# A change to a kernel

A Trainium2 kernel in raw Bass for eight cores. Each change is traced through the code before it is run; then its result is given, and at the end why.

## The inputs

The reference program's inputs, by name, type and shape, before any split over the cores:

~~~text
L0_attn_x: float32 [4, 1024, 128]
L0_attn_Wq: float32 [128, 128]
L0_attn_Wk: float32 [128, 128]
L0_attn_Wv: float32 [128, 128]
L0_attn_Wo: float32 [128, 128]
L0_attn_bo: float32 [128]
L0_attn_rel_emb: float32 [17]
L0_ffn_W_in: float32 [128, 128]
L0_ffn_b_in: float32 [128]
L0_ffn_W_gate: float32 [128, 8]
L0_ffn_b_gate: float32 [8]
L0_ffn_W1: float32 [8, 128, 512]
L0_ffn_b1: float32 [8, 512]
L0_ffn_W2: float32 [8, 512, 128]
L0_ffn_b2: float32 [8, 128]
L0_ffn_W_out: float32 [128, 128]
L0_ffn_b_out: float32 [128]
~~~

## The kernel

This version passes the check below. Parts that the changes do not touch are left out, as marked.

~~~python
from contextlib import ExitStack
from itertools import islice
import concourse.bass as bass
from concourse import mybir
F32 = mybir.dt.float32
BF16 = mybir.dt.bfloat16
I32 = mybir.dt.int32
ALU = mybir.AluOpType
ACT = mybir.ActivationFunctionType
AXX = mybir.AxisListType.X
P = 128
CORES = 8
BATCH = 4
SEQ = 1024
TILES = SEQ // P
QS = TILES // 2
CHUNK = 512
TPC = CHUNK // P
EXPERTS = 8
HID = 512
HT = HID // P
PIECES = 4
EPP = EXPERTS // PIECES
LOW_ROWS = 32
PAIR = LOW_ROWS + EXPERTS
HEADS = 16
HD = 8
CLIP = 16
GROUPS = HEADS // 4
BAND = 2 * P
EDGE = P - CLIP
LN_EPS = 1e-5
ROOT_GUESS = float(0x5F3759DF)
NEWTON_STEPS = 3
MASKED = -1e30
LOWEST = -3e38
SCALE = float(HD) ** -0.5
def columns(*widths):
    at, out = 0, {}
    for name, n in widths:
# ... lines 41 to 47 stand in the diff
P2, P2_ALL = columns(("bo", P), ("rel", CLIP + 1), ("wv", P),
                     ("wq", GROUPS * P), ("wk", GROUPS * P), ("wo", GROUPS * P))
def consts(padded):
    import numpy as np
    c = np.zeros((P, K1_ALL), np.float32)
    p = np.arange(P)
    r = p % 32
    c[:, K1["ident"]] = np.eye(P)
    c[p, K1["shift"].start + 160 + p] = 1.0
# ... lines 57 to 62 stand in the diff
    c[:, K1["kbias"]] = 1.0 * ((r >= 24) & (r <= 26))[:, None]
    c[:, K1["pad"]] = 1.0 if padded else 0.0
    c[:, K1["order"]] = EXPERTS - np.arange(EXPERTS)
    c[p, K1["head"].start + p // 32] = 1.0
    return c
def build(nc, x, k1, p1, p2, w1, w2, out):
    ctx = ExitStack()
    with ctx:
        def sb(name, shape, dt=F32):
            return ctx.enter_context(nc.sbuf_tensor(name, shape, dt))
        def sem(name):
            return ctx.enter_context(nc.semaphore(name))
        PS = ctx.enter_context(nc.psum_tensor("PS", [P, 8, CHUNK], F32))
        bank = [PS[:, i, :] for i in range(8)]
        X = sb("X", [P, TILES, P])
        c1, par1, par2 = sb("c1", [P, K1_ALL]), sb("par1", [P, P1_ALL]), sb("par2", [P, P2_ALL])
        ident, shift, neg, order = (c1[:, K1[n]] for n in ("ident", "shift", "neg", "order"))
        w_in, w_gate, b_in, b_gate, b1 = (par1[:, P1[n]] for n in ("w_in", "w_gate", "b_in", "b_gate", "b1"))
        w_out, b2t, b_out = (par1[:, P1[n]] for n in ("w_out", "b2t", "b_out"))
        bo, rel, wv = (par2[:, P2[n]] for n in ("bo", "rel", "wv"))
        wq, wk = par2[:, P2["wq"]], par2[:, P2["wk"]]
        wo = par2[:, P2["wo"]].rearrange("p (g n) -> p g n", g=GROUPS)
        W_PART = EXPERTS * HID
        weights = sb("weights", [P, 4, W_PART], BF16)
        w1_hi, w1_lo = (weights[:, k, :].rearrange("p (e h) -> p e h", e=EXPERTS) for k in (0, 1))
        w2_hi, w2_lo = (weights[:, k, :].rearrange("p (e t d) -> p e t d", e=EXPERTS, t=HT) for k in (2, 3))
        stage_km = sb("stage_km", [P, 2 * W_PART])
# ... lines 90 to 92 left out
        ident_bf, neg_bf = sb("ident_bf", [P, P], BF16), sb("neg_bf", [P, P], BF16)
        b2o, b2_hi, b2_lo = sb("b2o", [PAIR, P]), sb("b2_hi", [PAIR, P], BF16), sb("b2_lo", [PAIR, P], BF16)
        bn, mv = sb("bn", [P, TILES, 6]), sb("mv", [P, TILES, 2])
        rstd, var_eps, newton = sb("rstd", [P, TILES]), sb("var_eps", [P, TILES]), sb("newton", [P, TILES])
        xn = sb("xn", [P, TILES, P])
        t_hi, t_lo = sb("t_hi", [P, SEQ], BF16), sb("t_lo", [P, SEQ], BF16)
        xnT, h32 = sb("xnT", [P, 2, CHUNK]), sb("h32", [P, 2, CHUNK])
        shared = sb("shared", [P, (EXPERTS + HT) * CHUNK])
        shared_at = [0]
        def part_of_shared(*shape):
            n, names = 1, "abc"[:len(shape)]
            for d in shape:
                n *= d
            first = shared_at[0]
            shared_at[0] += n
            return shared[:, first:first + n].rearrange(f"p ({' '.join(names)}) -> p {' '.join(names)}",
                                                        **dict(zip(names, shape)))
        mid32 = part_of_shared(2, HT, CHUNK)
        mid_hi, mid_lo = sb("mid_hi", [P, 2, HT, CHUNK], BF16), sb("mid_lo", [P, 2, HT, CHUNK], BF16)
        routeT = sb("routeT", [PAIR, CHUNK], BF16)
        route_pair = sb("route_pair", [P, TILES, PAIR], BF16)
        logits, oh1, oh2, rtmp, route = (sb(n, [P, TILES, EXPERTS]) for n in ("logits", "oh1", "oh2", "rtmp", "route"))
        top1, top2, rt1, rt2 = (sb(n, [P, TILES]) for n in ("top1", "top2", "rt1", "rt2"))
        wq_sc = sb("wq_sc", [P, 2, GROUPS * P])
# ... lines 117 to 122 stand in the diff
        QF, QB = sb("QF", [P, GROUPS, CHUNK], BF16), sb("QB", [P, GROUPS, CHUNK], BF16)
        ip_hi = mid_lo[:, 0, 0:3, :]
        low_rows = sb("low_rows", [P, 2, P], BF16)
        PBUF = 3
        pr_hi = sb("pr_hi", [P, PBUF, CHUNK], BF16)
        Kfull = [sb("Kfull", [P, GROUPS, CHUNK], BF16), mid_hi[:, 0, :, :]]
        RING = 4
        shared_at[0] = 0
        T = part_of_shared(RING, 4, BAND)
        cs, turned = part_of_shared(2, CHUNK), part_of_shared(CHUNK)
        mxp = sb("mxp", [P, RING, 4, 3])
        M4 = sb("M4", [P, RING, P], BF16)
        nmax, nmr = sb("nmax", [P, RING, 4]), sb("nmr", [P, RING, 4])
        PT = sb("PT", [P, RING, 4, P])
        rec = sb("rec", [P, 4 * QS])
        ctxn = xnT[:, 1, :]
        s_x = [sem(f"x_loaded{c}") for c in range(2)]
        s_k1, s_p1, s_p2 = sem("constants_loaded"), sem("first_parameters_loaded"), sem("parameters_loaded")
        s_st1 = [sem(f"w1_staged{k}") for k in range(PIECES)]
        s_st2 = [sem(f"w2_staged{k}") for k in range(PIECES)]
        s_hi, s_lo = sem("w1_hi_ready"), sem("w1_lo_ready")
        s_fold, s_hi2, s_lo2 = sem("w2_folded"), sem("w2_hi_ready"), sem("w2_lo_ready")
        s_vc = sem("vector_chain")
        s_bf, s_blank = sem("bf16_constants_ready"), sem("blank_ready")
        s_b2full, s_b2sum, s_b2hi, s_b2 = (sem("b2_" + n) for n in ("folded", "summed", "hi_ready", "ready"))
        s_zero, s_one = sem("zeros_ready"), sem("ones_ready")
        s_scale, s_scaled, s_ahi, s_aw = (sem("attention_" + n) for n in ("scale", "scaled", "hi", "weights_ready"))
# ... lines 150 to 158 left out
        a = {s_: sem("attn_" + s_) for s_ in (
            "xn_ready", "tr_full", "hi_ready", "lo_ready", "x_biased", "pr_full", "pr_hi", "pr_done", "k_ready",
# ... lines 161 to 179 left out
        reader = {3: None, 4: None, 5: None, 6: None, 7: None}
        def wait_bank(pe, b):
            if reader[b] is not None:
                pe.wait_ge(*reader[b])
# ... lines 184 to 189 left out
        def dve_layer_norm(dve, t0, tiles, xn_ready, root_by_pool=False):
# ... lines 191 to 197 left out
            yield from gap(dve, dve.tensor_scalar(var_eps[:, ts], mv[:, ts, 1], LN_EPS, None, ALU.add))
            guess = dve.tensor_scalar(rstd[:].bitcast(I32)[:, ts], var_eps[:].bitcast(I32)[:, ts], -0.5, ROOT_GUESS,
                                      ALU.mult, ALU.add)
# ... lines 201 to 206 left out
            for _ in range(0 if root_by_pool else NEWTON_STEPS):
                yield from gap(dve, dve.scalar_tensor_tensor(out=newton[:, ts], in0=rstd[:, ts], scalar=-0.5, in1=rstd[:, ts],
                                                   op0=ALU.mult, op1=ALU.mult))
                yield from gap(dve, dve.tensor_tensor(newton[:, ts], newton[:, ts], var_eps[:, ts], ALU.mult))
                yield from gap(dve, dve.scalar_tensor_tensor(out=rstd[:, ts], in0=newton[:, ts], scalar=1.5, in1=rstd[:, ts],
                                                   op0=ALU.add, op1=ALU.mult))
            for t in range(t0, t0 + tiles):
                dve.tensor_scalar(xn[:, t, :], X[:, t, :], mv[:, t, 0:1], rstd[:, t:t + 1],
                                  ALU.subtract, ALU.mult).then_inc(xn_ready, 1)
                yield
        def pool_root(pool, t0, tiles):
            ts = slice(t0, t0 + tiles)
            pool.wait_ge(s_guess, 1)
            for step in range(NEWTON_STEPS):
                pool.tensor_tensor(newton[:, ts], rstd[:, ts], rstd[:, ts], ALU.mult).then_inc(s_root_chain, 1)
                pool.wait_ge(s_root_chain, 3 * step + 1)
                pool.tensor_tensor(newton[:, ts], newton[:, ts], var_eps[:, ts], ALU.mult).then_inc(s_root_chain, 1)
                pool.wait_ge(s_root_chain, 3 * step + 2)
                pool.tensor_scalar(newton[:, ts], newton[:, ts], -0.5, 1.5, ALU.mult, ALU.add).then_inc(s_root_chain, 1)
                pool.wait_ge(s_root_chain, 3 * step + 3)
                ins = pool.tensor_tensor(rstd[:, ts], rstd[:, ts], newton[:, ts], ALU.mult)
# ... lines 228 to 230 left out
        def pe_transpose_tiles(pe, b, t0, tiles, xn_ready, seen, tr_full):
            wait_bank(pe, b)
            for k in range(tiles):
                pe.wait_ge(xn_ready, seen + k + 1)
                ins = pe.matmul(bank[b][:, P * k:P * (k + 1)], xn[:, t0 + k, :], ident, start=(k == 0), stop=True,
                                is_transpose=True, skip_group_check=True)
            ins.then_inc(tr_full, 1)
        PIECE = EPP * HID
# ... lines 239 to 241 left out
        def act_w1_hi(act, k):
            act.wait_ge(s_st1[k], 16)
            act.activation(weights[:, 0, piece(k)], stage[:, 0, piece(k)], ACT.Identity).then_inc(s_hi, 1)
        def pool_w1_lo(pool, k):
            pool.wait_ge(s_hi, k + 1)
            for half in range(2):
                cols = slice(k * PIECE + half * PIECE // 2, k * PIECE + (half + 1) * PIECE // 2)
                ins = pool.tensor_tensor(weights[:, 1, cols], stage[:, 0, cols], weights[:, 0, cols], ALU.subtract)
# ... lines 250 to 252 left out
        def pe_fold(pe, e):
# ... lines 254 to 261 left out
            reader[b] = (s_lo2, e + 1)
        def act_fold(act, e):
            act.wait_ge(s_fold, e + 1)
            act.activation(w2_hi[:, e, :, :].rearrange("p t d -> p (t d)"), bank[fold_bank(e)], ACT.Identity,
                           scale=0.5).then_inc(s_hi2, 1)
        def dve_fold(dve, e):
            dve.wait_ge(s_hi2, e + 1)
            dve.scalar_tensor_tensor(out=w2_lo[:, e, :, :].rearrange("p t d -> p (t d)"), in0=bank[fold_bank(e)],
                                     scalar=0.5, in1=w2_hi[:, e, :, :].rearrange("p t d -> p (t d)"),
                                     op0=ALU.mult, op1=ALU.subtract).then_inc(s_lo2, 1)
        B2_BANK = 7
        def pe_fold_bias(pe):
            wait_bank(pe, B2_BANK)
            pe.matmul(bank[B2_BANK][0:PAIR, 0:P], b2t, w_out, start=True, stop=True).then_inc(s_b2full, 1)
            reader[B2_BANK] = (s_b2sum, 1)
        def act_fold_bias(act):
            act.wait_ge(s_b2sum, 1)
            act.activation(b2_hi[:], b2o[:], ACT.Identity, scale=0.5).then_inc(s_b2hi, 1)
        def dve_fold_bias(dve):
            dve.wait_ge(s_b2full, 1)
            dve.tensor_tensor(b2o[:], bank[B2_BANK][0:PAIR, 0:P], b_out[0:PAIR, :], ALU.add).then_inc(s_b2sum, 1)
        def dve_fold_bias_lo(dve):
            dve.wait_ge(s_b2hi, 1)
            dve.scalar_tensor_tensor(out=b2_lo[:], in0=b2o[:], scalar=0.5, in1=b2_hi[:],
                                     op0=ALU.mult, op1=ALU.subtract).then_inc(s_b2, 1)
# ... lines 287 to 314 left out
        def wait_part(engine, n, kind, q, k):
            column = {"hi": 2, "lo": 3}[kind]
# ... lines 317 to 319 left out
        def pe_ffn_transposes(pe, n, c):
# ... lines 321 to 323 left out
            reader[b] = (F[n]["xnT_ready"], c + 1)
        def pe_ffn_hidden(pe, n, c):
# ... lines 326 to 330 left out
            reader[b] = (F[n]["h32_ready"], c + 1)
        def pe_ffn_gate(pe, n, c):
# ... lines 333 to 339 left out
            reader[b] = (F[n]["lg_ready"], c + 1)
        def ffn_pe(pe, n):
            f, CH = F[n], len(CHUNKS[n])
            def route_rows(c):
# ... lines 344 to 352 left out
                reader[7] = (f["rT_ready"], c + 1)
            def bias_sum(c):
# ... lines 355 to 363 left out
                reader[6] = (f["b2_added"], c + 1)
            def up(c, e):
                cols, width = tokens_of(n, c), width_of(n, c)
# ... lines 367 to 371 left out
                for ht in range(HT):
# ... lines 373 to 376 left out
                    pe.matmul(bank[ht][:, 0:width], w_h, t_hi[:, cols], start=True, stop=False)
                    pe.matmul(bank[ht][:, 0:width], w_h, t_lo[:, cols], start=False, stop=False)
                    pe.matmul(bank[ht][:, 0:width], w_l, t_hi[:, cols], start=False, stop=True).then_inc(f["up_full"], 1)
            def down(c, e):
                s, q = e % 2, c * EXPERTS + e
                hi, lo = mid_of(mid_hi, n, q, 0, HT), mid_of(mid_lo, n, q, 0, HT)
# ... lines 383 to 385 left out
                for k, (first, last, _, _) in enumerate(PARTS[n]):
                    wait_part(pe, n, "hi", q, k)
                    wait_part(pe, n, "lo", q, k)
                    for ht in range(first, last):
                        for t in range(CHUNKS[n][c][1]):
                            o, cols = bank[4 + s][:, P * t:P * (t + 1)], slice(P * t, P * (t + 1))
                            m_h, m_l = hi[:, ht, cols], lo[:, ht, cols]
                            pe.matmul(o, m_h, w2_hi[:, e, ht, :], start=(ht == 0 and t == 0), stop=False,
                                      skip_group_check=True)
                            pe.matmul(o, m_h, w2_lo[:, e, ht, :], start=False, stop=False, skip_group_check=True)
                            ins = pe.matmul(o, m_l, w2_hi[:, e, ht, :], start=False, stop=(ht == HT - 1),
                                            skip_group_check=True)
                ins.then_inc(f["dn_full"], 1)
                reader[4 + s] = (f["added"], q + 1)
            if n == 1:
                pe.wait_ge(s_blank, 1)
                pe_blank(pe, BLANKS[0])
                pe.wait_ge(s_k1, 16)
                pe.wait_ge(s_p1, 16)
                pe_ffn_transposes(pe, n, 0)
                pe_ffn_hidden(pe, n, 0)
                pe_blank(pe, BLANKS[1])
                pe_fold(pe, 0)
                pe_ffn_gate(pe, n, 0)
                pe_fold(pe, 1)
                pe_fold_bias(pe)
            for c in range(CH):
                for e in range(EXPERTS):
                    up(c, e)
# ... lines 415 to 422 stand in the diff
                    if n == 1 and c == 0 and e < EXPERTS - 2:
                        pe_fold(pe, e + 2)
                    if (n, c, e) == (1, 1, 3):
                        attn_pe_input(pe, 0)
                    if (n, c, e) == (2, 0, 1):
                        pe_event(pe, "O", LAST_BLOCK)
                    if e == ROUTE_AT[n, c] + 1:
# ... lines 430 to 437 stand in the diff
                attn_pe_project(pe, BEHIND[0])
                for k in range(len(IN_PLACE)):
                    attn_pe_project_in_place(pe, k)
                for i in BEHIND[1:]:
                    attn_pe_project(pe, i)
        def act_ffn_transposed(act, n, c):
            act.wait_ge(F[n]["tr_full"], c + 1)
            act.activation(xnT[:, c, 0:width_of(n, c)], bank[INPUT_BANKS[n, c][0]][:, 0:width_of(n, c)],
                           ACT.Identity).then_inc(F[n]["xnT_ready"], 1)
        def act_ffn_hidden_hi(act, n, c):
            act.wait_ge(F[n]["h32_ready"], c + 1)
            act.activation(t_hi[:, tokens_of(n, c)], h32[:, c, 0:width_of(n, c)],
                           ACT.Identity).then_inc(F[n]["hi_ready"], 1)
        def act_route_exp(act, n, c):
            ts = tiles_of(n, c)
            act.wait_ge(F[n]["rt_d"], c + 1)
            act.activation(rt2[:, ts], rt1[:, ts], ACT.Exp).then_inc(F[n]["rt_e"], 1)
        def ffn_act(act, n):
            f, CH = F[n], len(CHUNKS[n])
            def route_copy(c):
                act.wait_ge(f["rT_full"], c + 1)
                act.activation(routeT[:, 0:width_of(n, c)], bank[7][0:PAIR, 0:width_of(n, c)],
                               ACT.Identity).then_inc(f["rT_ready"], 1)
            if n == 1:
                act.wait_ge(s_k1, 16)
                act.activation(ident_bf[:], ident, ACT.Identity)
                act.activation(neg_bf[:], neg, ACT.Identity).then_inc(s_bf, 1)
# ... lines 465 to 469 left out
            for c in range(CH):
                for e in range(EXPERTS):
# ... lines 472 to 487 left out
                    width = width_of(n, c)
                    for k, (first, last, hi_by, _) in enumerate(PARTS[n]):
                        if q >= UNIT_BUFFERS[n]:
                            wait_part(act, n, "lo", q - UNIT_BUFFERS[n], k)
                        for ht in range(first, last):
                            act.wait_ge(f["up_full"], q * HT + ht + 1)
                            act.activation(units_of(n, c, q, ht, ht + 1)[:, 0, :], bank[ht][:, 0:width], ACT.Relu,
                                           bias=b1[:, HT * e + ht:HT * e + ht + 1]).then_inc(f["mid32_ready"], 1)
                            if n == 1:
                                act.activation(mid_of(mid_hi, n, q, ht, ht + 1)[:, 0, :], bank[ht][:, 0:width], ACT.Relu,
                                               bias=b1[:, HT * e + ht:HT * e + ht + 1]).then_inc(f["hi_act"], 1)
                        if n == 2 and hi_by == "act":
                            act.wait_ge(f["mid32_ready"], q * HT + last)
                            act.activation(mid_of(mid_hi, n, q, first, last), units_of(n, c, q, first, last),
                                           ACT.Identity).then_inc(f["hi_act"], 1)
                        if (n, c, e, k) == (2, 0, 7, 0):
                            act_ffn_hidden_hi(act, n, 1)
                    if (n, c, e) == (1, 0, 0):
                        act_fold_bias(act)
                    if (n, c, e) == (2, 0, 5):
                        act_ffn_transposed(act, 2, 1)
                    if (n, c, e) == (1, 0, 0):
                        act_route_exp(act, 1, 0)
                    if (n, c, e) in ((1, 0, EXPERTS - 1), (2, 1, 1)):
                        act_route_exp(act, n, 1)
# ... lines 513 to 521 stand in the diff
                    attn_act_hi_in_place(act, k)
                for i in BEHIND[1:]:
                    attn_act_project(act, i)
        def dve_ffn_hidden(dve, n, c):
            dve.wait_ge(F[n]["h_full"], c + 1)
            dve.tensor_scalar(h32[:, c, 0:width_of(n, c)], bank[INPUT_BANKS[n, c][1]][:, 0:width_of(n, c)], b_in, None,
                              ALU.add).then_inc(F[n]["h32_ready"], 1)
        def dve_ffn_hidden_lo(dve, n, c):
            cols = tokens_of(n, c)
            dve.wait_ge(F[n]["hi_ready"], c + 1)
            dve.tensor_tensor(t_lo[:, cols], h32[:, c, 0:width_of(n, c)], t_hi[:, cols],
                              ALU.subtract).then_inc(F[n]["lo_ready"], 1)
        def dve_ffn_gate(dve, n, c):
            tiles = CHUNKS[n][c][1]
            dve.wait_ge(F[n]["lg_full"], c + 1)
            dve.tensor_tensor(logits[:, tiles_of(n, c), :],
                              bank[INPUT_BANKS[n, c][2]][:, 0:tiles * EXPERTS].rearrange("p (t e) -> p t e", t=tiles),
                              b_gate.unsqueeze(1).to_broadcast([P, tiles, EXPERTS]),
                              ALU.add).then_inc(F[n]["lg_ready"], 1)
            dve.wait_ge(F[n]["lg_ready"], c + 1)
        def largest(dve, bc, ordb, src, oh, top, tmp):
            yield from gap(dve, dve.tensor_reduce(top, src, AXX, ALU.max))
            yield from gap(dve, dve.tensor_tensor(oh, src, top.unsqueeze(2).to_broadcast(bc), ALU.is_ge))
            yield from gap(dve, dve.tensor_tensor(oh, oh, ordb, ALU.mult))
# ... lines 546 to 548 left out
        def route_weights(dve, n, c):
# ... lines 550 to 555 left out
            yield from gap(dve, dve.scalar_tensor_tensor(out=rm, in0=o1, scalar=LOWEST, in1=lg,
                                                         op0=ALU.mult, op1=ALU.add))
# ... lines 558 to 561 left out
            yield from gap(dve, dve.tensor_scalar(t1, r2, 1.0, None, ALU.add))
            yield from gap(dve, dve.reciprocal(t2, t1))
            yield from gap(dve, dve.tensor_tensor(r2, r2, t2, ALU.mult))
            dve.tensor_tensor(o1, o1, t2.unsqueeze(2).to_broadcast(bc), ALU.mult)
            yield from gap(dve, dve.tensor_tensor(o2, o2, r2.unsqueeze(2).to_broadcast(bc), ALU.mult))
            yield from gap(dve, dve.tensor_tensor(rte, o1, o2, ALU.add))
# ... lines 568 to 572 left out
        def ffn_dve(dve, n):
            f, CH = F[n], len(CHUNKS[n])
            def parts(c, e, between, n_between):
# ... lines 576 to 578 left out
                for k, (first, last, hi_by, lo_by) in enumerate(PARTS[n]):
                    hi, lo = mid_of(mid_hi, n, q, first, last), mid_of(mid_lo, n, q, first, last)
                    units = units_of(n, c, q, first, last)
                    if hi_by == "dve":
                        dve.wait_ge(f["mid32_ready"], q * HT + last)
                        dve.tensor_copy(hi, units).then_inc(f["hi_dve"], 1)
                        advance(between, n_between)
                    if lo_by == "dve":
                        wait_part(dve, n, "hi", q, k)
                        dve.tensor_tensor(lo, units, hi, ALU.subtract).then_inc(f["lo_dve"], 1)
                        advance(between, n_between)
            def add(c, e):
# ... lines 591 to 594 left out
                for k in range(tiles):
                    ins = dve.scalar_tensor_tensor(out=X[:, t0 + k, :], in0=bank[4 + e % 2][:, P * k:P * (k + 1)],
                                                   scalar=route[:, t0 + k, e:e + 1], in1=X[:, t0 + k, :],
                                                   op0=ALU.mult, op1=ALU.add)
                ins.then_inc(f["added"], 1)
            def add_bias(c, e):
# ... lines 601 to 604 left out
                dve.tensor_tensor(Xc, bank[6][:, 0:P * tiles].rearrange("p (t d) -> p t d", t=tiles), Xc,
                                  ALU.add).then_inc(f["b2_added"], 1)
# ... lines 607 to 617 left out
            for c in range(CH):
                for e in range(EXPERTS):
# ... lines 620 to 647 left out
                            dve.wait_ge(a["x_added"], LAST_BLOCK + 1)
                            norm = dve_layer_norm(dve, *CHUNKS[2][1], F[2]["xn_ready"], root_by_pool=True)
                            small = islice(norm, 4)
                        if (c, e) == (0, 4):
                            small = norm
                        if (c, e) == (0, 7):
                            dve_ffn_hidden_lo(dve, 2, 1)
                        if (c, e) == (1, 0):
                            dve_ffn_gate(dve, 2, 1)
                            small = route_weights(dve, 2, 1)
                        pace = 2
                        if (c, e) == (0, 0):
                            dve_event(dve, "ND", LAST_BLOCK)
                    if n == 1 and c == 0 and e < EXPERTS - 1:
                        dve_fold(dve, e + 1)
                    parts(c, e, small, pace)
                    if (n, c, e) == (1, 0, 0):
                        dve_fold_bias_lo(dve)
                    if (n, c, e) in ((1, 0, 1), (1, 0, 3), (1, 1, 0), (1, 1, 2), (1, 1, 7), (2, 0, 4), (2, 1, 2)):
                        finish(small)
                    if (n, c, e) == (2, 0, 1):
                        dve_event(dve, "OD", LAST_BLOCK)
                    if (n, c, e) == (2, 0, 6):
                        dve_ffn_hidden(dve, 2, 1)
# ... lines 672 to 686 stand in the diff
            f, CH = F[n], len(CHUNKS[n])
            if n == 1:
                for k in range(PIECES):
                    pool_w1_lo(pool, k)
                for step in range(4):
                    pool_attention_weights(pool, step)
                for part in range(2):
                    attn_pool_keys(pool, KEYS[0], 2 * part, 2 * part + 2)
        def dve_band(dve):
            dve.wait_ge(s_p2, 16)
            yield from gap(dve, dve.tensor_scalar(rel_diff[:], rel[:, 0:CLIP], rel[:, CLIP:CLIP + 1], None,
                                                  ALU.subtract))
            yield from gap(dve, dve.memset(A[:], 0.0))
            for dist in range(CLIP):
                yield from gap(dve, dve.scalar_tensor_tensor(out=A[:, EDGE:], in0=shift[:, 144 + dist:144 + dist + P + CLIP],
                                                             scalar=rel_diff[:, dist:dist + 1], in1=A[:, EDGE:],
                                                             op0=ALU.mult, op1=ALU.add))
            yield from gap(dve, dve.tensor_scalar(A[:], A[:], rel[:, CLIP:CLIP + 1], None, ALU.add))
            dve.tensor_scalar(msk[:], neg, 0.0, None, ALU.is_lt)
            yield from gap(dve, dve.tensor_scalar(m2[:], A[:, P:], -1.0, 1.0, ALU.mult, ALU.add))
            yield from gap(dve, dve.tensor_tensor(m2[:], m2[:], msk[:], ALU.mult))
            yield from gap(dve, dve.tensor_tensor(A[:, P:], A[:, P:], m2[:], ALU.add))
            dve.tensor_copy(A0[:, P:], A[:, P:])
            yield from gap(dve, dve.tensor_scalar(keep[:], c1[:, K1["pad"]], -1.0, 1.0, ALU.mult, ALU.add))
            yield from gap(dve, dve.tensor_scalar(A0[:, 0:P], A[:, 0:P], keep[:], c1[:, K1["pad"]],
                                                  ALU.mult, ALU.add))
        def attention_weight(i):
            return (wq_sc[:, 0, :], wq_sc[:, 1, :], wk)[i]
        def wa_flat(w, i):
            return w[:, i, :, :].rearrange("p g c -> p (g c)")
        def act_attention_weights(act, step):
            if step == 0:
# ... lines 719 to 724 stand in the diff
                act.activation(wq_sc[:, 0, :], wq, ACT.Identity, scale=sq_far[:]).then_inc(s_scaled, 1)
            elif step == 1:
                act.wait_ge(s_scaled, 1)
                act.activation(wa_flat(wa_hi, 0), attention_weight(0), ACT.Identity)
                act.activation(wa_flat(wa_hi, 1), attention_weight(1), ACT.Identity)
            else:
                act.activation(wa_flat(wa_hi, 2), attention_weight(2), ACT.Identity)
                act.activation(wv_hi[:], wv, ACT.Identity).then_inc(s_ahi, 1)
        def pool_attention_weights(pool, step):
            if step == 0:
                pool.wait_ge(s_ahi, 1)
            if step < 3:
                pool.tensor_tensor(wa_flat(wa_lo, step), attention_weight(step), wa_flat(wa_hi, step), ALU.subtract)
            else:
                pool.tensor_tensor(wv_lo[:], wv, wv_hi[:], ALU.subtract).then_inc(s_aw, 1)
        FAR, NEAR, KEY_EVEN, KEY_ODD = range(4)
# ... lines 741 to 753 stand in the diff
        def attn_pe_input(pe, chunk):
            b = ATTN_INPUT_BANK[chunk]
            pe_transpose_tiles(pe, b, TPC * chunk, TPC, a["xn_ready"], TPC * chunk, a["tr_full"])
            reader[b] = (a["lo_ready"], chunk + 1)
        def attn_act_input(act, chunk):
            act.wait_ge(a["tr_full"], chunk + 1)
            act.activation(t_hi[:, CHUNK * chunk:CHUNK * (chunk + 1)], bank[ATTN_INPUT_BANK[chunk]],
                           ACT.Identity).then_inc(a["hi_ready"], 1)
        def attn_dve_input(dve, chunk):
            cols = slice(CHUNK * chunk, CHUNK * (chunk + 1))
            dve.wait_ge(a["hi_ready"], chunk + 1)
            dve.tensor_tensor(t_lo[:, cols], bank[ATTN_INPUT_BANK[chunk]], t_hi[:, cols],
# ... lines 766 to 774 stand in the diff
                pe.wait_ge(s_aw, 1)
            wait_bank(pe, b)
            pe.matmul(bank[b], wa_hi[:, w, g, :], t_hi[:, cols], start=True, stop=False)
# ... lines 778 to 785 stand in the diff
            pe.matmul(bank[k], wa_hi[:, w, LOWERED, :], t_hi[:, 0:CHUNK], start=True, stop=False)
            pe.matmul(bank[k], wa_lo[:, w, LOWERED, :], t_hi[:, 0:CHUNK], start=False, stop=False)
            pe.matmul(bank[k], wa_hi[:, w, LOWERED, :], t_lo[:, 0:CHUNK], start=False,
                      stop=True).then_inc(a["ip_full"], 1)
        def attn_act_hi_in_place(act, k):
            act.wait_ge(a["ip_full"], k + 1)
            bias = c1[:, K1["kbias" if IN_PLACE[k][0] == KEY_ODD else "qbias"]]
            act.activation(ip_hi[:, k, :], bank[k], ACT.Identity, bias=bias).then_inc(a["ip_hi"], 1)
        def attn_pe_lower_in_place(pe, k):
            pe.wait_ge(a["ip_hi"], k + 1)
            rows = low_rows[:, int(IN_PLACE[k][0] == KEY_ODD), :]
            pe.matmul(bank[k], rows, ip_hi[:, k, :], start=False, stop=True,
                      skip_group_check=True).then_inc(a["ip_low"], 1)
        def attn_act_in_place(act, k):
            act.wait_ge(a["ip_low"], k + 1)
            dst = (Kfull[0], QF, QB)[k][:, LOWERED, :]
            act.activation(dst, bank[k], ACT.Identity).then_inc(a["ip_done"], 1)
        def attn_act_project(act, i):
# ... lines 804 to 821 stand in the diff
            if what == KEY_EVEN:
                lo = P
                dve.scalar_tensor_tensor(out=keys_full(i)[:, 0:P], in0=hi[:, 0:P], scalar=c1[:, K1["klo0"]],
                                         in1=src[:, 0:P], op0=ALU.mult, op1=ALU.add)
            dve.scalar_tensor_tensor(out=keys_full(i)[:, lo:], in0=hi[:, lo:], scalar=c1[:, K1["klo"]],
                                     in1=src[:, lo:], op0=ALU.mult, op1=ALU.add).then_inc(a["pr_done"], 1)
        def key_place(what, g, j):
            return KM[:, g, j, :].rearrange("p (s two k) -> p s two k", two=2, k=P)[:, :, int(what == KEY_ODD), :]
        def attn_pool_keys(pool, i, first=0, last=4):
            if i == KEYS[0]:
                pool.wait_ge(s_lo, PIECES)
                pool.wait_ge(s_lo2, EXPERTS)
            pool.wait_ge(a["pr_done"], i + 1)
            for j in range(first, last):
                head = c1[:, K1["head"].start + j:K1["head"].start + j + 1]
                ins = pool.tensor_tensor(key_place(*PROJ[i], j), keys_full(i).rearrange("p (s k) -> p s k", k=P),
                                         head.unsqueeze(2).to_broadcast([P, QS, P]), ALU.mult)
            if last == 4:
                ins.then_inc(a["k_ready"], 1)
        def attn_pool_keys_in_place(pool):
            pool.wait_ge(a["ip_done"], 1)
            pool.wait_ge(a["k_first"], 1)
            for j in range(4):
                head = c1[:, K1["head"].start + j:K1["head"].start + j + 1]
                ins = pool.tensor_tensor(key_place(KEY_ODD, LOWERED, j),
                                         Kfull[0][:, LOWERED, :].rearrange("p (s k) -> p s k", k=P),
                                         head.unsqueeze(2).to_broadcast([P, QS, P]), ALU.mult)
            ins.then_inc(a["k_ready"], 1)
        def attn_act_keys(act, i, ready, first=0, last=4):
            act.wait_ge(a["pr_done"], i + 1)
            for j in range(first, last):
                head = c1[:, K1["head"].start + j:K1["head"].start + j + 1]
                ins = act.activation(key_place(*PROJ[i], j), keys_full(i).rearrange("p (s k) -> p s k", k=P), ACT.Identity,
                                     scale=head)
            if last == 4:
                ins.then_inc(ready, 1)
        def attn_dve_keys(dve, i):
            dve.wait_ge(s_lo, PIECES)
            dve.wait_ge(s_lo2, EXPERTS)
            dve.wait_ge(a["pr_done"], i + 1)
            for j in range(4):
                head = c1[:, K1["head"].start + j:K1["head"].start + j + 1]
                ins = dve.tensor_scalar(key_place(*PROJ[i], j), keys_full(i).rearrange("p (s k) -> p s k", k=P),
                                        head, None, ALU.mult)
# ... lines 866 to 868 left out
        def attn_pe_values(pe, r):
            wait_bank(pe, value_bank(r))
            for k in range(TPC):
# ... lines 872 to 875 left out
                ins = pe.matmul(o, t_lo[:, tok], wv_hi[:], start=False, stop=True, skip_group_check=True)
            ins.then_inc(a["v_full"], 1)
            reader[value_bank(r)] = (a["v_ready"], r + 1)
        def attn_act_values(act, r):
# ... lines 880 to 882 left out
            act.activation(vaug[:, TPC * r:TPC * (r + 1), :, 0:HD].rearrange("p t h d -> p (t h) d"),
                           bank[value_bank(r)].rearrange("p (th d) -> p th d", d=HD), ACT.Identity).then_inc(a["v_ready"], 1)
# ... lines 885 to 990 left out
        def pe_event(pe, kind, i):
            if kind == "B":
# ... lines 993 to 998 left out
                if t % 2 == 0 and 2 * t < len(STAGES) and n == 0 and u == 0:
                    pe.wait_ge(a["pr_done"], EVEN + g + 1)
# ... lines 1001 to 1008 left out
                for j in (2 * u, 2 * u + 1):
# ... lines 1010 to 1012 left out
                    if far:
                        ins = pe.matmul(bank[j][:, 0:far], QF[:, g, qs], KM[:, g, j, k0:k1_],
                                        start=not band, stop=True, skip_group_check=True)
                    if band:
                        ins = pe.matmul(bank[j][:, far:far + BAND], QB[:, g, qs], KM[:, g, j, k1_:k1_ + BAND],
                                        start=False, stop=True, skip_group_check=True)
                ins.then_inc(b_full[u], 1)
                for k in range(BLANKS_BEHIND.get(i, 0)):
# ... lines 1021 to 1023 left out
            elif kind == "MP":
# ... lines 1025 to 1030 left out
                pe.matmul(bank[7][:, 0:P], ident_bf[:], QF[:, g, P * s:P * (s + 1)], start=True, stop=False,
# ... lines 1032 to 1034 left out
                reader[7] = (a["mt_done"], n)
            elif kind == "S":
# ... lines 1037 to 1044 left out
                for j in range(4):
                    o = slice(P * j, P * (j + 1))
                    if kt >= 2 * s:
                        ins = pe.matmul(bk[:, o], T[:, t % RING, j, P * (kt - 2 * s):P * (kt - 2 * s + 1)], ident,
                                        start=(j == 0), stop=True, is_transpose=True, skip_group_check=True)
                    else:
                        ins = pe.matmul(bk[:, o], KM[:, g, j, P * kt:P * (kt + 1)], QF[:, g, P * s:P * (s + 1)],
                                        start=(j == 0), stop=True, skip_group_check=True)
                ins.then_inc(a["s_full"], 1)
                reader[4 + i % 2] = (a["exp_done"], i + 1)
            elif kind == "PV":
# ... lines 1056 to 1069 left out
                reader[6] = (a["cs_ready"], t // QS + 1)
            elif kind == "O":
# ... lines 1072 to 1079 left out
                reader[b] = (a["x_added"], i + 1)
# ... lines 1081 to 1086 left out
        def act_event(act, kind, i):
# ... lines 1088 to 1093 left out
            elif kind == "MA":
# ... lines 1095 to 1098 left out
                act.activation(QF[:, g, P * s:P * (s + 1)], bank[7][:, 0:P], ACT.Identity).then_inc(a["mt_done"], 1)
            elif kind == "CS":
# ... lines 1101 to 1103 left out
                act.activation(cs[:, i % 2, :], bank[6], ACT.Identity).then_inc(a["cs_ready"], 1)
# ... lines 1105 to 1112 left out
        def pool_event(pool, kind, i):
            if kind == "M":
# ... lines 1115 to 1120 left out
                if STAGES[i][1]:
# ... lines 1122 to 1126 left out
                    pool.tensor_tensor(nmr[:, r, :], m4v[:, :, 24], m4v[:, :, 25], ALU.add).then_inc(a["nm_ready"], 1)
                    pool.wait_ge(a["nm_ready"], n)
                pool.tensor_tensor(T[:, r, :, :], T[:, r, :, :],
                                   lowest[:, r, :].unsqueeze(2).to_broadcast([P, 4, BAND]),
                                   ALU.add).then_inc(a["td_ready"], 1)
                if i < 4:
                    attn_pool_keys(pool, KEYS[-1], i, i + 1)
                if i == 4:
                    pool.wait_ge(a["xn_ready"], TPC)
                    pool.tensor_tensor(X[:, 0:QS, :], X[:, 0:QS, :], bo.unsqueeze(1).to_broadcast([P, QS, P]),
                                       ALU.add).then_inc(a["x_biased"], 1)
        first_route = route_weights(nc.vector, 2, 0)
        first_norm = dve_layer_norm(nc.vector, *CHUNKS[2][0], F[2]["xn_ready"])
        def normalise(dve, i):
# ... lines 1141 to 1143 left out
            yield from gap(dve, dve.reciprocal(rec[:], blocks[:, :, HD]))
            yield from gap(dve, dve.tensor_tensor(blocks[:, :, 0:HD], blocks[:, :, 0:HD],
                                                  rec[:].unsqueeze(2).to_broadcast([P, 4 * QS, HD]), ALU.mult))
# ... lines 1147 to 1149 left out
        def dve_event(dve, kind, i):
            if kind == "R":
# ... lines 1152 to 1168 left out
                for j in (2 * u, 2 * u + 1):
                    ins = dve.tensor_tensor_reduce(out=T[:, r, j, :], in0=bank[j][:, far:far + BAND], in1=a_[:],
                                                   scale=1.0, scalar=LOWEST, op0=ALU.mult, op1=ALU.max,
                                                   accum_out=mxp[:, r, j, 2:3])
                ins.then_inc(b_free[u], 1)
            elif kind == "M":
# ... lines 1175 to 1181 left out
                if i == 0:
                    for late in range(LATE, len(PROJ)):
                        attn_dve_project(dve, late)
            elif kind == "ND":
                finish(normalise(dve, i))
            elif kind == "OD":
# ... lines 1188 to 1194 left out
                dve.tensor_tensor(Xq, bank[block_bank(i)][:, 0:P * len(slots)].rearrange("p (t d) -> p t d", d=P), Xq,
                                  ALU.add).then_inc(a["x_added"], 1)
# ... lines 1197 to 1213 left out
        def attention_pe(pe):
# ... lines 1215 to 1218 left out
            for i in range(EVEN, len(PROJ)):
                attn_pe_project(pe, i)
# ... lines 1221 to 1223 left out
        def attention_act(act):
# ... lines 1225 to 1228 left out
            attn_act_project(act, EVEN)
            attn_act_project(act, EVEN + 1)
            attn_act_values(act, 0)
            attn_act_project(act, EVEN + 2)
            attn_act_project(act, EVEN + 3)
# ... lines 1234 to 1237 left out
        def attention_dve(dve):
            dve.wait_ge(F[1]["added"], 2 * EXPERTS)
            finish(dve_layer_norm(dve, TPC, TPC, a["xn_ready"]))
            for i in BEHIND:
                if i == BEHIND[-1]:
                    attn_dve_input(dve, 1)
                attn_dve_project(dve, i)
            for i in range(EVEN, LATE):
                attn_dve_project(dve, i)
# ... lines 1247 to 1257 left out
        def _(sp):
# ... lines 1259 to 1265 left out
            sp.dma_start(c1[:], k1).then_inc(s_k1, 16)
# ... lines 1267 to 1279 left out
        def _(pool):
# ... lines 1281 to 1284 left out
            pool.memset(vaug[:, :, :, HD:HD + 1], 1.0).then_inc(s_one, 1)
# ... lines 1286 to 1303 left out
def kernel(**inputs):
# ... lines 1305 to 1311 left out
    def heads_three_times(w):
        v = np.zeros((P, HEADS, 32), np.float32)
        for r in range(3):
            v[:, :, HD * r:HD * (r + 1)] = w.reshape(P, HEADS, HD)
# ... lines 1316 to 1322 left out
    wo[:, 0:HD] = given("attn_Wo").reshape(GROUPS, 4, HD, P).transpose(1, 2, 0, 3)
# ... lines 1324 to 1332 left out
    for core in range(CORES):
# ... lines 1334 to 1343 left out
    for core in range(CORES):
# ... lines 1345 to 1347 left out
~~~

## The check

Each version is built for the chip and then run in the instruction-level simulator with its race detector on. The run must end, and the outputs must be finite and agree with the reference within bounds. A version can fail by a data race, a semaphore race, a deadlock, NaN or inf, wrong values, a read of memory that it has not written, or a refusal by the build. The simulator fills memory that was never written with NaN and refuses most reads of bytes that still belong to an earlier tile.

## Change 1, to the kernel above

~~~diff
--- before.py
+++ after.py
@@ -41,7 +41,7 @@
         out[name] = slice(at, at + n)
         at += n
     return out, at
-K1, K1_ALL = columns(("ident", P), ("shift", 320), ("neg", P), ("qlo", 1), ("klo", 1), ("klo0", 1), ("qbias", 1),
+K1, K1_ALL = columns(("ident", P), ("shift", 320), ("neg", P), ("qlo", 1), ("klo", 1), ("klo0", 1), ("qbias", 1), ("qneg", 1),
                      ("kbias", 1), ("pad", 1), ("order", EXPERTS), ("head", 4))
 P1, P1_ALL = columns(("w_in", P), ("w_gate", EXPERTS), ("b_in", 1), ("b_gate", EXPERTS), ("b1", EXPERTS * HT),
                      ("w_out", P), ("b2t", PAIR), ("b_out", P))
@@ -57,6 +57,7 @@
     c[:, K1["neg"]] = np.where(p[None, :] > p[:, None], MASKED, 0.0)
     c[:, K1["qlo"]] = (1.0 * (r == 26) - ((r >= HD) & (r < 2 * HD)))[:, None]
     c[:, K1["qbias"]] = 1.0 * (r == 26)[:, None]
+    c[:, K1["qneg"]] = -1.0 * ((r >= HD) & (r < 2 * HD))[:, None]
     klo = 1.0 * ((r == 24) | (r == 25)) - ((r >= 2 * HD) & (r < 3 * HD))
     c[:, K1["klo"]] = klo[:, None]
     c[:, K1["klo0"]] = (klo + (MASKED if padded else 0.0) * (r == 26))[:, None]
@@ -117,6 +118,7 @@
         wa_hi, wa_lo = sb("wa_hi", [P, 3, GROUPS, P], BF16), sb("wa_lo", [P, 3, GROUPS, P], BF16)
         wv_hi, wv_lo = sb("wv_hi", [P, P], BF16), sb("wv_lo", [P, P], BF16)
         A, A0 = sb("A", [P, BAND]), sb("A0", [P, BAND])
+        far_neg = sb("far_neg", [P, 1])
         sq_far, rel_diff, keep = sb("sq_far", [P, 1]), sb("rel_diff", [P, CLIP]), sb("keep", [P, 1])
         msk, m2 = sb("msk", [P, P]), sb("m2", [P, P])
         vaug = sb("vaug", [P, TILES, HEADS, 32])
@@ -415,8 +417,8 @@
                     if e == ROUTE_AT[n, c]:
                         route_rows(c)
                     if c and n == 1:
-                        if e >= 5:
-                            attn_pe_project(pe, 2 * (e - 5))
+                        if 5 <= e < 7:
+                            attn_pe_project(pe, 3 * (e - 5))
                     behind = c * EXPERTS + e - DOWN_LAG[n]
                     if behind >= 0:
                         down(*divmod(behind, EXPERTS))
@@ -430,8 +432,8 @@
                         bias_sum(c)
                     if c == 0 and 0 <= e - INPUT_AT[n] <= 2:
                         (pe_ffn_transposes, pe_ffn_hidden, pe_ffn_gate)[e - INPUT_AT[n]](pe, n, 1)
-                    if c and n == 1 and e >= 5:
-                        attn_pe_project(pe, 2 * (e - 5) + 1)
+                    if c and n == 1 and 5 <= e < 7:
+                        attn_pe_project(pe, 3 * (e - 5) + 1)
             for behind in range(CH * EXPERTS - DOWN_LAG[n], CH * EXPERTS):
                 down(*divmod(behind, EXPERTS))
             if n == 1:
@@ -513,9 +515,9 @@
                     if n == 1 and c:
                         if e == 4:
                             attn_act_input(act, 0)
-                        if e >= 5:
-                            attn_act_project(act, 2 * (e - 5))
-                            attn_act_project(act, 2 * (e - 5) + 1)
+                        if 5 <= e < 7:
+                            for i in range(3 * (e - 5), 3 * (e - 4)):
+                                attn_act_project(act, i)
             if n == 1:
                 attn_act_project(act, BEHIND[0])
                 for k in range(len(IN_PLACE)):
@@ -672,15 +674,16 @@
                     if (n, c) == (1, 1):
                         if e == 4:
                             attn_dve_input(dve, 0)
-                        if e >= 5:
-                            attn_dve_project(dve, 2 * (e - 5))
+                        if 5 <= e < 7:
+                            attn_dve_project(dve, 3 * (e - 5))
                     behind = c * EXPERTS + e - DOWN_LAG[n]
                     if behind >= 0:
                         add(*divmod(behind, EXPERTS))
                     if e == ROUTE_AT[n, c] + 1:
                         add_bias(c, e)
-                    if (n, c) == (1, 1) and e >= 5:
-                        attn_dve_project(dve, 2 * (e - 5) + 1)
+                    if (n, c) == (1, 1) and 5 <= e < 7:
+                        attn_dve_project(dve, 3 * (e - 5) + 1)
+                        attn_dve_project(dve, 3 * (e - 5) + 2)
             for behind in range(CH * EXPERTS - DOWN_LAG[n], CH * EXPERTS):
                 add(*divmod(behind, EXPERTS))
         def ffn_pool(pool, n):
@@ -719,6 +722,7 @@
                 act.wait_ge(s_p2, 16)
                 act.activation(low_rows[:, 0, :], ident, ACT.Identity, scale=c1[:, K1["qlo"]])
                 act.activation(low_rows[:, 1, :], ident, ACT.Identity, scale=c1[:, K1["klo"]])
+                act.activation(far_neg[:], rel[:, CLIP:CLIP + 1], ACT.Identity, scale=c1[:, K1["qneg"]])
                 act.activation(sq_far[:], rel[:, CLIP:CLIP + 1], ACT.Identity, scale=SCALE).then_inc(s_scale, 1)
                 act.activation(wq_sc[:, 1, :], wq, ACT.Identity, scale=SCALE)
                 act.wait_ge(s_scale, 1)
@@ -741,13 +745,13 @@
         PROJ = []
         LOWERED = GROUPS - 1
         for g in range(LOWERED):
-            PROJ += [(KEY_ODD, g), (FAR, g), (NEAR, g)]
+            PROJ += [(KEY_ODD, g), (NEAR, g), (FAR, g)]
         EVEN = len(PROJ)
         PROJ += [(KEY_EVEN, g) for g in range(GROUPS)]
         LATE = EVEN + 2
         BEHIND = range(6, EVEN)
         KEYS = [i for i, (what, _) in enumerate(PROJ) if what in (KEY_EVEN, KEY_ODD)]
-        PROJ_BANKS = (7, 6, 7, 6, 7, 6, 7, 4, 5, 7, 4, 6, 5)
+        PROJ_BANKS = (7, 6, 6, 7, 6, 6, 7, 5, 5, 7, 4, 6, 5)
         def proj_bank(i):
             return PROJ_BANKS[i]
         ATTN_INPUT_BANK = (7, 6)
@@ -766,9 +770,12 @@
                               ALU.subtract).then_inc(a["lo_ready"], 1)
         def attn_pe_project(pe, i):
             what, g = PROJ[i]
+            if what == FAR:
+                return
             chunk = 1 if what == KEY_EVEN else 0
             cols = slice(CHUNK * chunk, CHUNK * (chunk + 1))
-            w = {FAR: 0, NEAR: 1}.get(what, 2)
+            w = 1 if what == NEAR else 2
+            uses = 2 if what == NEAR else 1
             b = proj_bank(i)
             if i in (0, EVEN):
                 pe.wait_ge(a["hi_ready"], chunk + 1)
@@ -778,8 +785,8 @@
             pe.matmul(bank[b], wa_lo[:, w, g, :], t_hi[:, cols], start=False, stop=False)
             if i in (0, EVEN):
                 pe.wait_ge(a["lo_ready"], chunk + 1)
-            pe.matmul(bank[b], wa_hi[:, w, g, :], t_lo[:, cols], start=False, stop=True).then_inc(a["pr_full"], 1)
-            reader[b] = (a["pr_done"], i + 1)
+            pe.matmul(bank[b], wa_hi[:, w, g, :], t_lo[:, cols], start=False, stop=True).then_inc(a["pr_full"], uses)
+            reader[b] = (a["pr_done"], i + uses)
         IN_PLACE = ((KEY_ODD, 2), (FAR, 0), (NEAR, 1))
         def attn_pe_project_in_place(pe, k):
             w = IN_PLACE[k][1]
@@ -804,18 +811,25 @@
             act.wait_ge(a["pr_full"], i + 1)
             if i >= PBUF:
                 act.wait_ge(a["pr_done"], i + 1 - PBUF)
-            bias = c1[:, K1["qbias" if PROJ[i][0] in (FAR, NEAR) else "kbias"]]
+            if PROJ[i][0] == FAR:
+                act.activation(pr_hi[:, i % PBUF, :], bank[proj_bank(i)], ACT.Identity, scale=far_neg[:],
+                               bias=c1[:, K1["qbias"]]).then_inc(a["pr_hi"], 1)
+                return
+            bias = c1[:, K1["qbias" if PROJ[i][0] == NEAR else "kbias"]]
             act.activation(pr_hi[:, i % PBUF, :], bank[proj_bank(i)], ACT.Identity, bias=bias).then_inc(a["pr_hi"], 1)
         def keys_full(i):
             what, g = PROJ[i]
             return Kfull[int(what == KEY_EVEN)][:, g, :]
         def attn_dve_project(dve, i):
             what, g = PROJ[i]
-            dve.wait_ge(a["pr_hi"], i + 1)
+            dve.wait_ge(a["pr_hi"], i + 2 if what == NEAR else i + 1)
             src, hi = bank[proj_bank(i)], pr_hi[:, i % PBUF, :]
-            if what in (FAR, NEAR):
-                dst = QF[:, g, :] if what == FAR else QB[:, g, :]
-                dve.scalar_tensor_tensor(out=dst, in0=hi, scalar=c1[:, K1["qlo"]], in1=src,
+            if what == FAR:
+                dve.scalar_tensor_tensor(out=QF[:, g, :], in0=src, scalar=rel[:, CLIP:CLIP + 1], in1=hi,
+                                         op0=ALU.mult, op1=ALU.add).then_inc(a["pr_done"], 1)
+                return
+            if what == NEAR:
+                dve.scalar_tensor_tensor(out=QB[:, g, :], in0=hi, scalar=c1[:, K1["qlo"]], in1=src,
                                          op0=ALU.mult, op1=ALU.add).then_inc(a["pr_done"], 1)
                 return
             lo = 0
~~~

### Trace

1. The hunks in order:
 - `K1` gains a one-column `qneg`; later columns of `c1` move by one.
 - `consts` fills it with -1 at r = 8..15.
 - A new SBUF tensor `far_neg` [P,1].
 - PE in (1,1): projections 0 and 1 at e=5, 3 and 4 at e=6, none at e=7.
 - ACT in (1,1): 0,1,2 at e=5 and 3,4,5 at e=6.
 - DVE in (1,1): 0, add, 1, 2 at e=5 and 3, add, 4, 5 at e=6.
 - ACT weight step 0 writes `far_neg`.
 - `PROJ` swaps to (KEY_ODD, NEAR, FAR); banks become 7,6,6,7,6,6,7,5,5,7,4,6,5.
 - `attn_pe_project` returns for FAR; NEAR raises `pr_full` by 2 and records `pr_done` i+2.
 - ACT forms the FAR high part from NEAR's bank with `scale=far_neg[:]`.
 - DVE waits i+2 for NEAR and forms QF from the same bank.

2. Constants. Is any column of `c1` addressed by a fixed number? The printed uses go through `K1[...]`, and `K1["head"].start + j` moves along. `dma_start(c1[:], k1)` covers the whole tensor. `qneg` is assigned on all 128 rows by a [P,1] broadcast. Growth is 4 bytes in `c1` plus one small tensor, so no space sum is due. How `k1` is declared in DRAM is left out.

3. Who writes `far_neg`, and is it complete before use? ACT writes it after `act.wait_ge(s_p2, 16)`, from `rel[:, CLIP]` and `c1`, and ACT waited `s_k1` when it made `ident_bf`. The first use as `scale` is projection 2, on the same engine. The Trainium skill's Vector page warns that an ACT result used as the next op's scale can be stale without a semaphore. Here the next instruction writes `sq_far` with `.then_inc(s_scale, 1)` and ACT then does `act.wait_ge(s_scale, 1)`. ScalarE is a strict FIFO and `far_neg` precedes the signalled op. Further, `s_aw` gates PE's projection 0: it follows `s_ahi`, raised by a later ACT step, and ACT waits for PE's `pr_full`. That closes it.

4. Does DVE see `rel` loaded? FAR reads `rel[:, CLIP:CLIP+1]` on DVE. It first waits `pr_hi` >= 3, raised by ACT after ACT's own `s_p2` wait. The load is ordered before the read even if `dve_band` has not started.

5. Semaphore values. PE's `pr_full`: projection 0 gives 1; 1 gives 3; 3 gives 4; 4 gives 6; 6 gives 7; 7 gives 9; 9..12 give 10..13. ACT waits i+1: for i=1 it needs 2 and gets 3; i=2 needs 3; i=4 needs 5 and gets 6; i=5 needs 6; i=7 needs 8 and gets 9; i=8 needs 9; i=9 needs 10. No wait is met by an earlier projection: before NEAR 1 the value is 1, before NEAR 7 it is 7. Only PE raises it in the printed code. Is an increment of 2 legal on a matmul? The Trainium skill's overview lists compute semaphores as incremented by 1 and DMA ones by 16. It describes no failure for 2, and no printed builder check settles it. This stays a residual risk of refusal.

6. DVE and banks. Projection 1 waits `pr_hi` >= 3, so both ACT reads of bank 6 are over before DVE reads it; projection 2 also waits 3. That avoids an ACT/DVE collision. For 4 and 5 the value is 6; for 7 and 8 it is 9. PE's refill of bank 6 by projection 4 waits `pr_done` >= 3, that is after QF is written. Projection 3 in bank 7 waits `pr_done` >= 1; projection 6 in bank 7 waits 4.

7. `pr_hi` slots, PBUF=3. ACT i=3 overwrites slot 0 after `pr_done` >= 1; i=4 slot 1 after 2; i=5 slot 2 after 3; i=7 slot 1 after 5; i=8 slot 2 after 6. DVE's completions come in the order 0,1,2,3,..., so each slot's reader is past.

8. Can the wider wait close a cycle? At e=5, PE issues projection 0, the down, then 1, before `up` of e=6. ACT reaches 0,1,2 after its e=5 relus; those need only `pr_full` 1 and 3, and no `pr_done`. DVE's projection 0 needs ACT's 0; then come the add and a possible `add_bias`; then 1 and 2 need ACT's 2. If bank 6 still holds the bias sum, PE's 1 waits for `b2_added`, which DVE issues before its own projection 1. At e=6, PE's 3 needs `pr_done` 1 and its 4 needs 3, all from DVE's e=5. ACT's 5 needs 3 as well. DVE's 4 waits ACT's 5, which waits PE's 4, already free. `ROUTE_AT` is left out, but the e=5 positions of projections 0 and 1 are unchanged. No cycle appears in the printed lines.

9. The tail. PE: 6 in bank 7, the in-place work in banks 0..2, 7 in bank 5, 8 returns. Bank 5's reader is the last down on s=1, `added` 16. DVE completes its adds before `attention_dve`. ACT's 7 and 8 need `pr_done` 5 and 6, both reached at e=6. DVE's 7 then waits `pr_hi` 9, which depends on no later DVE work. Before 8, DVE runs `attn_dve_input(dve, 1)` on bank 6. PE's input there waits the reader (`pr_done`, 6), reached before. Between DVE's 7 and 8 nothing overwrites bank 5: PE's next user is projection 12, waiting for `pr_done` 9.

10. Does a later PE read of QF or QB lose an order it relied on? Projection 10 in bank 4 no longer waits for `pr_done` 8, only for `added` 15. Projection 12 still waits for `pr_done` 9, as bank 5's reader was i+1=9 for the old projection 8 and is 7+2=9 now. PE queues 12 inside the `range(EVEN, len(PROJ))` loop. So all QF and QB of groups 0..2 are written before PE passes it. KEYS remains 0,3,6,9,10,11,12, so the Pool waits keep their meaning.

11. Operands. FAR on DVE: `in0` PSUM fp32, `in1` SBUF bf16, a fp32 pointer scalar in SBUF, output bf16 in SBUF. One tensor is from PSUM and all start in partition 0, legal by the skill's Vector and PSUM rules. ACT reads PSUM with pointer scale and bias, legal.

12. Values. NEAR's bank is S = SCALE·q. ACT gives h = bf16(-f·S) at r=8..15, 0 elsewhere, plus 1 at r=26, where S is 0 since `heads_three_times` fills only rows 0..23. QF = f·S + h gives bf16(f·S) at rows 0..7 and 16..23, the low remainder at 8..15, and 1 at 26. The old formula gave the same layout from wq·SCALE·f. Is f alike on every partition? `dve_band` applies `rel` per query row and `sq_far` applies it per model dimension, so it must be replicated. Rounding is symmetric in sign, so -h equals the bf16 high part of rows 0..7. NEAR still uses `qbias` and `qlo`, weight 1. In-place FAR uses index 0 of `wa_hi`, still produced by weight step 1.

13. Weighing. No race, cycle or wrong value follows from the printed lines. The riskiest access is the shared read of bank 6 or 5 by two ACT and two DVE instructions; `dve.wait_ge(a["pr_hi"], i + 2 if what == NEAR else i + 1)` and `reader[b] = (a["pr_done"], i + uses)` close it. The matmul increment of 2 and the omitted lines leave some doubt. The forecast is that the version passes.

Verdict before the run: it passes the check (chance of passing: 82 in 100).

### Result

The version passed the check. It also gave the right result on a Trainium2 chip.

## Why change 1 passed

A near version failed with a data race:

~~~text
PsumBankConflict: PSUM bank conflict (core 0): DVE READ(PS) and the earlier Activation READ(PS) both use PSUM bank 6, partitions 0-31, and nothing orders them: the earlier instruction is Activation instruction #149 and engine DVE is only synchronized with Activation instructions through #148.
Prior Instruction I-1744 : ACT Activation wait:S[attn_pr_full]>=3 out=[dt.bfloat16@pr_hi_set+1024:[[1536, 128], [1, 512]]] in=[dt.float32@PS_set+3072:[[4096, 128], [1, 512]], dt.float32@c1_set+579:[[595, 128], [1, 1]], dt.float32@far_neg_set:[[1, 128], [1, 1]], 0] func=ActivationFunctionType.Identity  update:S[attn_pr_hi]++1
[cut]
~~~

From that version to this one:

~~~diff
--- before.py
+++ after.py
@@ -823,5 +823,5 @@
         def attn_dve_project(dve, i):
             what, g = PROJ[i]
-            dve.wait_ge(a["pr_hi"], i + 1)
+            dve.wait_ge(a["pr_hi"], i + 2 if what == NEAR else i + 1)
             src, hi = bank[proj_bank(i)], pr_hi[:, i % PBUF, :]
             if what == FAR:
~~~

The weak place is one PSUM bank read by two engines twice. PE now fills bank 6 once for projections 1 (NEAR) and 2 (FAR). ACT reads it for both, and so does DVE.

The deciding rule is on the Trainium skill's PSUM page: two engines may not access the same bank and quadrant at once, reads against reads included. The message reports the same rule.

`dve.wait_ge(a["pr_hi"], i + 2 if what == NEAR else i + 1)` makes DVE's projection 1 wait for 3, so both ACT reads precede either DVE read. The near version waited for `i + 1`, which is 2. ACT's projections 0 and 1 bring the count to 2, while its projection 2 may still be reading.

The message fits. Activation #149 waits `attn_pr_full` >= 3, writes `pr_hi_set+1024` (slot 2), takes `far_neg_set`, and reads `PS_set+3072` (bank 6). That is projection 2. DVE was ordered only through #148, likely ACT's projection 1. The message does not print the DVE instruction; likely it is projection 1's read.

The refill side is held by `reader[b] = (a["pr_done"], i + uses)`, which makes PE's projection 4 wait for 3 before it rewrites bank 6. A version without that line was not run.

The trace in hindsight. The forecast was right. Step 6 decided it: projection 1 waits for `pr_hi` >= 3, "so both ACT reads of bank 6 are over before DVE reads it". Steps 5, 7 and 8 carried the counts, slots and cycle test.

The result settles step 5's doubt: the matmul increment of 2 was accepted by the build and ran on the chip. Steps 2 and 8 left the declaration of `k1` and the value of `ROUTE_AT` open, and neither caused a failure. Step 9's "PE's next user is projection 12" rests partly on the left-out `value_bank`. Step 12's replicated `rel` was inferred from its uses, and the right result supports it.

To carry over. When one PSUM fill comes to serve two uses, check that the second engine's first read waits for the first engine's last read of that bank, and that the refill waits for the last use. A wait for the matching use alone leaves reads by two engines able to collide.
